# A change to a kernel

A Trainium2 kernel in raw Bass. Each change is traced through the code before it is run; then its result is given, and at the end why.

## The inputs

From the reference program:

~~~python
kernel_name = 'mk_xattn_ffn_d2_seqx_r8_1f17cd'
~~~

The reference program's inputs, by name, type and shape:

~~~text
x: float32 [8, 128, 512]
ctx_4096: float32 [8, 128, 512]
mask_1x1xSxS2_ff0: float32 [1, 1, 128, 128]
L0_xattn_Wq: float32 [512, 512]
L0_xattn_bq: float32 [512]
L0_xattn_Wk: float32 [512, 512]
L0_xattn_bk: float32 [512]
L0_ffn_W: float32 [512, 512]
L0_ffn_b: float32 [512]
L0_ffn_A: float32 [64, 512]
L0_ffn_B: float32 [512, 64]
L0_ffn_gate_w: float32 [4, 512]
L0_ffn_gate_b: float32 [4]
L1_xattn_q_proj_w: float32 [4096, 512]
L1_xattn_k_proj_w: float32 [1024, 512]
L1_xattn_v_proj_w: float32 [1024, 512]
L1_xattn_o_proj_w: float32 [512, 4096]
L1_xattn_q_norm_w: float32 [128]
L1_xattn_k_norm_w: float32 [128]
L1_ffn_gate_w: int32 [512, 1792]
L1_ffn_gate_z: int32 [4, 1792]
L1_ffn_gate_s: float32 [4, 1792]
L1_ffn_up_w: int32 [512, 1792]
L1_ffn_up_z: int32 [4, 1792]
L1_ffn_up_s: float32 [4, 1792]
L1_ffn_down_w: int32 [1792, 512]
L1_ffn_down_z: int32 [14, 512]
L1_ffn_down_s: float32 [14, 512]
~~~

## The kernel

This version passes the check below. Parts that the changes do not touch are left out, as marked.

~~~python
from contextlib import ExitStack
import concourse.bass as bass
from concourse import mybir
F32 = mybir.dt.float32
F32R = mybir.dt.float32r
I32 = mybir.dt.int32
ALU = mybir.AluOpType
ACT = mybir.ActivationFunctionType
AX_X = mybir.AxisListType.X
P = 128
T = 8
HALF = T // 2
D = 512
KT = D // P
TOK = T * P
NKV = 8
REP = 4
RANKS = (8, 16, 32, 64)
# ... lines 19 to 27 left out
WQ0, WKEY, WFFN, WVAL = 12, 16, 24, 28
WGRP = 36
# ... lines 30 to 33 left out
STEPS = NKV * T
DONE = T + STEPS
BODY = 2 * T
def cross_attention_ffn(nc, x, ctx, ctxT, wk0, wq0, bqk, wkey, wffn, wval, agT, bTb, gate_b, norm_w, mask,
                        wqo, ffn_w, ffn_z, ffn_s, out):
    with ExitStack() as stack:
        def sb(name, shape, dt=F32):
            return stack.enter_context(nc.sbuf_tensor(name, shape, dt))
        def sem(name):
            return stack.enter_context(nc.semaphore(name))
        resid = sb("resid", [P, T, D])
        xnT_hi = sb("xnT_hi", [P, KT, TOK], F32R)
        xnT_lo = sb("xnT_lo", [P, KT, TOK], F32R)
        split = sb("split", [P, 4, 2 * KT * D], F32R)
        kv = sb("kv", [P, 2 * T * KT * 2 * P])
        raw = sb("raw", [P, 2, D])
        tb = sb("tb", [P, 2 * D])
        land = sb("land", [P, 2, 2 * D])
        headT = sb("headT", [P, D])
# ... lines 53 to 59 left out
        ident = sb("ident", [P, P])
        mask_sb = sb("mask_sb", [P, P])
        mhalf = sb("mhalf", [P, T])
        eps = sb("eps", [P, T])
        eps_sum = sb("eps_sum", [P, REP])
        bias = sb("bias", [P, 2 * KT])
        nw = sb("nw", [P, 2])
        wqk = sb("wqk", [P, 1])
# ... lines 68 to 75 left out
        ssq = sb("ssq", [P, 2, REP])
        msq = sb("msq", [P, 2, REP])
        rms = sb("rms", [P, 4, REP])
        nmax = sb("nmax", [P, T])
        rsum = sb("rsum", [P, T])
        rinv = sb("rinv", [P, T])
        sc = sb("sc", [P, T, NR])
# ... lines 83 to 88 stand in the diff
            return raw[:, i, :] if i < 2 else land[:, 1, (i - 2) * D:(i - 1) * D]
        QUART = KT * TOK
        q0T = kv[:, 0:QUART].rearrange("p (m n) -> p m n", m=KT)
        k0T = kv[:, QUART:2 * QUART].rearrange("p (m n) -> p m n", m=KT)
        ctxn = kv[:, 2 * QUART:3 * QUART].rearrange("p (b n) -> p b n", b=T)
        xnT32 = kv[:, 3 * QUART:4 * QUART].rearrange("p (m n) -> p m n", m=KT)
        o = 2 * QUART
        hs = kv[:, o:o + T * RMAX].rearrange("p (b n) -> p b n", b=T)
        hmT = kv[0:RMAX + 1, o + T * RMAX:o + T * RMAX + TOK]
# ... lines 98 to 104 stand in the diff
        def unit_raw(par, which):
            a = (2 * par + which) * UW
            return kv[:, a:a + UW]
        def gated(par):
            a = 4 * UW + par * TOK
            return kv[:, a:a + TOK]
        accT = kv[:, 2 * QUART:3 * QUART].rearrange("p (c n) -> p c n", c=KT)
        upped, tmp_a, tmp_b, tmp_c = (kv[:, 3 * QUART + k * TOK:3 * QUART + (k + 1) * TOK] for k in range(4))
        hidden = tb[:]
        def unit_w(par, part):
            return split[:, 1 - par, part * D:(part + 1) * D]
        def unit_h(par, part):
            a = (2 * par + part) * TOK
            return split[:, 2:4, :].rearrange("p b n -> p (b n)")[:, a:a + TOK]
        def wbuf(b, part):
            return split[:, b, part * KT * D:(part + 1) * KT * D].rearrange("p (m n) -> p m n", m=KT)
        def ctxT_half(h, part):
            return wbuf(2 + h, part)
# ... lines 123 to 129 stand in the diff
                k, h = c // 3, c % 3 - 1
                if h < 0:
                    return wbuf(0, part)[:, k, :]
                return ctxT_half(h, part)[:, k, :]
            if c < WKEY:
                return wbuf(1, part)[:, c - WQ0, :]
            if c < WFFN:
                return wbuf((c - WKEY) // KT, part)[:, c % KT, :]
            if c < WVAL:
                return wbuf(0, part)[:, c - WFFN, :]
            if c < WGRP:
                return wbuf(1 - (c - WVAL) // KT, part)[:, c % KT, :]
            g, k = divmod(c - WGRP, 2 * KT)
            return wbuf((WQ_BUF if k < KT else WO_BUF)[g % 2], part)[:, k % KT, :]
        def chunk_raw(c):
            if c < FIRST:
                return kv[:, 3 * QUART + c * D:3 * QUART + (c + 1) * D]
            return raw_slot(c % RING)
        p0T = (headT, prob)
        def as32(ap):
            return ap.bitcast(F32)
        def heads(ap):
            return ap.rearrange("p (h n) -> p h n", h=REP)
        def over(col, n):
            return col.unsqueeze(2).to_broadcast([P, col.shape[1], n])
        def tile(t):
            return slice(t * P, (t + 1) * P)
# ... lines 157 to 166 stand in the diff
            return land[:, c % 2, :].rearrange("p (b s h a) -> p b s h a", b=KT, s=2, h=REP)[:, :, which]
        def by_head(ap):
            return ap.rearrange("p (h b a) -> p b h a", h=REP, b=KT)
        pair = [stack.enter_context(nc.psum_tensor(f"pair{i}", [P, 2 * D], F32)) for i in range(4)]
        bank = [pair[i // 2][:, i % 2 * D:(i % 2 + 1) * D] for i in range(8)]
# ... lines 172 to 178 left out
        s_wqk = sem("wqk_ready")
# ... lines 180 to 192 left out
        s_xlo = sem("ln_lo")
# ... lines 194 to 201 left out
        s_pe0 = sem("probs0_copied")
        s_pv0 = sem("pv0")
        s_at0 = sem("attended0")
        s_ka = sem("key_product")
        s_ks = sem("key_squares")
# ... lines 207 to 214 stand in the diff
        s_one = sem("ones_row")
        s_he = sem("lora_copied")
        s_w = sem("ffn0_product")
        s_add = sem("resid_added")
# ... lines 219 to 226 left out
        s_qt = sem("q_copied")
        s_bw = sem("blocks_written")
        s_br = sem("blocks_landed")
        s_c = sem("scores")
# ... lines 231 to 268 left out
        def lo_done(eng, c):
            if isinstance(c, int) and c < WQ0 and c % 3:
                eng.wait_ge(s_loc, c - c // 3)
            elif isinstance(c, int) and c < WQ0:
                eng.wait_ge(s_lo, c // 3 + 1)
            elif isinstance(c, int) and c < WGRP + KT:
                eng.wait_ge(s_lo, c - WQ0 + KT + 1)
            elif isinstance(c, int) and c == WGRP + POOL_EARLY:
                eng.wait_ge(s_lo, WGRP + KT - WQ0 + KT + 1)
            elif isinstance(c, int) and c < WGRP + LATE:
                eng.wait_ge(s_elo, c - WGRP - KT + 1 - (c > WGRP + POOL_EARLY))
            else:
                eng.wait_ge(s_lo, c - WQ0 + KT + 1 - (LATE - KT - 1))
        def at(p, k):
            return k if p is None else BODY * p + k
# ... lines 284 to 293 left out
        LAST = UNITS - 1
# ... lines 295 to 320 left out
        def _(sp):
            def load(c, src):
                if c >= FIRST + RING:
                    lo_done(sp, c - RING)
                sp.dma_start(chunk_raw(c), src).then_inc(s_first[c] if c < FIRST else s_raw[c % RING], 16)
            for k in range(KT):
                load(3 * k, wk0[k])
                for h in range(2):
                    load(3 * k + 1 + h, ctxT[k, :, h * D:(h + 1) * D])
                if k in (1, 2):
                    half = slice(HALF * (k - 1), HALF * k)
                    sp.dma_start(resid[:, half, :], x[half].rearrange("b p d -> p b d")).then_inc(s_x[k - 1], 16)
# ... lines 333 to 348 stand in the diff
                lo_done(sp, WGRP + n - (2 if n >= KT + 2 else KT))
                sp.dma_start(raw[:, n % 2, :], wqo[n]).then_inc(s_wq[n % 2], 16)
            def bounce_columns(c):
                return slice(0 if c < STEPS else P, 2 * P if c >= PLAG else P)
            def bounce_write(c):
                cols = bounce_columns(c)
                if c < STEPS:
                    sp.wait_ge(s_tq, c + 1)
                if c >= PLAG:
                    sp.wait_ge(s_tp, c - PLAG + 1)
                if c >= 2:
                    sp.wait_ge(s_br, 16 * (c - 1))
                for quad in range(KT):
                    rows = slice(32 * quad, 32 * (quad + 1))
                    sp.dma_start(scr[c % 2][:, :, quad, cols].rearrange("d e c -> e d c"),
                                 tb[rows, :].rearrange("e (d c) -> e d c", d=KT)[:, :, cols]).then_inc(s_bw, 16)
            def bounce_read(c):
                cols = bounce_columns(c)
                sp.wait_ge(s_bw, 16 * KT * (c + 1))
                if c >= 2:
                    sp.wait_ge(s_qt, min(c - 1, STEPS))
                if c >= PLAG + 2:
                    sp.wait_ge(s_ptl, c - PLAG - 1)
                sp.dma_start(land[:, c % 2, :].rearrange("p (b c) -> p b c", b=KT)[:, :, cols],
                             scr[c % 2].rearrange("d e b c -> (d e) b c")[:, :, cols]).then_inc(s_br, 16)
# ... lines 374 to 387 left out
            def load_part(i, par, which):
                src = (ffn_w[i], ffn_z[bass.ds(i, 1), :].to_broadcast([P, UW]))[which]
                sp.dma_start(unit_raw(par, which).bitcast(I32), src).then_inc(s_uw[par], 16)
            for j in range(-LEAD, STEPS - 2):
# ... lines 392 to 398 stand in the diff
                    sp.wait_ge(s_uu, 2 * p + u + 1)
                    sp.wait_ge(s_ud, 2 * p + u + 1)
                    for which in range(2):
                        load_part(2 * p + u + 2, u, which)
            for t in range(T):
                by_pool = sum(k <= t for k in OUT_POOL)
                if t in OUT_POOL:
                    sp.wait_ge(s_po, by_pool)
                else:
                    sp.wait_ge(s_add, DONE + t + 1 - by_pool)
                sp.dma_start(out[t], resid[:, t, :]).then_inc(s_out, 16)
            sp.wait_ge(s_out, 16 * T)
        @block.gpsimd
        def _(pool):
            pool.memset(ident[:], 0.0).then_inc(s_const, 1)
            pool.memset(mhalf[:], -0.5).then_inc(s_const, 1)
# ... lines 415 to 417 left out
            pool.affine_select(out=ident[:], in_=ident[:], compare_op=ALU.not_equal, fill=1.0, base=0,
# ... lines 419 to 424 left out
            def ln_rstd(k, h):
                n = 2 * k + h
                first, end = LN_GROUPS[h] if k == 3 else (HALF * h, HALF * (h + 1))
                cols, size = slice(first, end), end - first
                pool.wait_ge(s_ag, T * k + end)
                pool.tensor_tensor(veps[:, cols], mv[:, cols, 1], eps[:, 0:size], ALU.add).then_inc(s_ve, 1)
                pool.wait_ge(s_ve, n + 1)
                pool.tensor_tensor(rstd[:, cols], veps[:, cols], mhalf[:, 0:size], ALU.pow).then_inc(s_rstd, 1)
            def rms_of(par, n, s_in, s_mid, s_done):
# ... lines 434 to 440 stand in the diff
            lo(3 * 2)
            lo(3 * 3)
            ln_rstd(0, 1)
            for c in range(WQ0, WFFN):
                lo(c)
            for m in range(2 * T):
                rms_of(m % 2, m + 1, s_ks, s_km, s_kr)
                if m in (1, 3):
                    ln_rstd(1, m // 2)
                if T + 1 <= m < T + 1 + KT:
                    lo(WFFN + m - (T + 1))
            for c in range(WVAL, WVAL + 2 * KT):
# ... lines 453 to 455 left out
            for c in range(WGRP, WGRP + KT):
                lo(c)
            def sub(i, p, cols, done):
                n, par = unit_at(p, i), i % 2
                turn = n // 2 if p is None else p + i // 2
                zero = unit_raw(par, 1)[:, cols].bitcast(I32)
                pool.wait_ge(s_uw[par], 32 * (turn + 1))
                pool.tensor_tensor(zero, unit_raw(par, 0)[:, cols].bitcast(I32), zero, ALU.subtract).then_inc(done, 1)
# ... lines 464 to 469 left out
            def hidden_lo(i, p):
                n, par = unit_at(p, i), i % 2
                pool.wait_ge(s_hh, n + 1)
                pool.tensor_tensor(unit_h(par, 1), hidden, as32(unit_h(par, 0)), ALU.subtract).then_inc(s_hl, 1)
# ... lines 474 to 493 left out
            def weight_lo(n, p):
                pool.wait_ge(s_wh, at(p, n) - KT + 1)
                pool.tensor_tensor(chunk_dst(WGRP + n, 1), raw[:, n % 2, :], as32(chunk_dst(WGRP + n, 0)),
                                   ALU.subtract).then_inc(s_lo, 1)
            def step(j, p):
# ... lines 499 to 505 left out
                if valid(j + LEAD - 1):
# ... lines 507 to 509 left out
                    pool.tensor_tensor(msq[:, i % 2, :], ssq[:, i % 2, :], eps_sum[:], ALU.add).then_inc(s_ms, 1)
# ... lines 511 to 513 left out
                    pool.tensor_tensor(rms[:, i % 4, :], msq[:, i % 2, :], mhalf[:, 0:REP], ALU.pow).then_inc(s_rr, 1)
# ... lines 515 to 577 left out
        def _(act):
            def hi(c):
# ... lines 580 to 584 left out
                act.activation(chunk_dst(c, 0), chunk_raw(c), ACT.Copy).then_inc(s_hi, 1)
            def ln_hi(k, t, keep=False):
# ... lines 587 to 589 left out
                if keep:
                    act.activation(xnT32[:, :, tile(t)], src, ACT.Copy)
                act.activation(xnT_hi[:, :, tile(t)], src, ACT.Copy).then_inc(s_xhi, 1)
            for c in range(WQ0):
# ... lines 594 to 596 left out
            hi(WQ0)
            act.wait_ge(s_small, 80)
            for n in range(4 * KT):
# ... lines 600 to 607 left out
                if 1 <= n < KT:
                    hi(WQ0 + n)
                if 2 * KT <= n < 3 * KT:
                    hi(WKEY + n - 2 * KT)
            for c in range(WKEY + KT, WFFN):
                hi(c)
            p0 = norm[:].rearrange("p a n -> p (a n)")
            for b in range(T):
                act.wait_ge(s_nm0, b // HALF + 1)
                act.activation(p0[:, tile(b)], bank[4 + b // HALF][:, tile(b % HALF)], ACT.Exp,
                               bias=nmax[:, b:b + 1], scale=SCALE0, accum_out=rsum[:, b:b + 1]).then_inc(s_ex0, 1)
            for h in range(2):
                act.wait_ge(s_pt0, HALF * (h + 1))
                act.activation(p0T[h][:], bank[h][:], ACT.Copy).then_inc(s_pe0, 1)
            def squares(src, par, s_done):
                for h in range(REP):
# ... lines 624 to 646 stand in the diff
                if c == WVAL:
                    act.wait_ge(s_ka, 2 * T)
                hi(c)
            for h in range(2):
                act.wait_ge(s_ht, HALF * (h + 1))
                act.activation(hmT[0:RMAX, h * D:(h + 1) * D], bank[4 + h][0:RMAX, :], ACT.Copy).then_inc(s_he, 1)
            act.wait_ge(s_w, T)
            for c in range(WVAL + KT, WGRP):
                hi(c)
            def copy_values(m):
                act.wait_ge(s_v, m + 1)
                vb, t = divmod(m, T)
                act.activation(val[:, t * NKV * P + vb * D:t * NKV * P + (vb + 1) * D], bank[6 + m % 2][:],
                               ACT.Copy).then_inc(s_ve1, 1)
            for m in range(T + 3):
# ... lines 662 to 664 left out
                for c in ((WGRP, WGRP + 1, WGRP + 2), (WGRP + 3,))[m - T + 1] if T - 1 <= m <= T else ():
                    hi(c)
            def weight_hi(n, p):
                turn = (n - KT) // 2 + 1 if p is None else BODY // 2 * p + (n - KT) // 2 + 1
# ... lines 669 to 676 left out
                act.activation(chunk_dst(WGRP + n, 0), raw[:, n % 2, :], ACT.Copy).then_inc(s_wh, 1)
            def step(j, p):
                def valid(k):
                    return 0 <= k and (p is not None or k < STEPS)
                if valid(j):
# ... lines 682 to 684 left out
                    act.activation(aoT_hi[:], bank[6][:], ACT.Copy).then_inc(s_ah, 1)
                if valid(j + LEAD - 1):
# ... lines 687 to 692 left out
                    for h in range(REP):
# ... lines 694 to 700 left out
                if p is not None or 0 <= j < STEPS - 10:
                    weight_hi(10 + j, p)
                if valid(j + LEAD - 1):
                    i = j + LEAD - 1
# ... lines 705 to 711 stand in the diff
                    if i >= 1 or p is not None:
                        act.wait_ge(s_e, at(p, i))
                    act.activation(vcur_hi[:], val[:, bass.ds(g * P + (i % T) * NKV * P, P)], ACT.Copy)\
                        .then_inc(s_vh, 1)
# ... lines 716 to 718 left out
                if valid(j + 2):
# ... lines 720 to 723 left out
                    act.activation(by_head(probT_hi[:]), landed(i + PLAG, 1), ACT.Copy).then_inc(s_pt, 1)
                if valid(j + 4):
# ... lines 726 to 729 left out
                    for h in range(REP):
# ... lines 731 to 733 left out
            def ready(i, p, cols, part, done):
                act.activation(unit_w(i % 2, part), unit_raw(i % 2, 1)[:, cols].bitcast(I32), ACT.Copy).then_inc(done, 1)
# ... lines 736 to 754 left out
            with act.Fori(0, STEPS // BODY - 1) as p:
                for j in range(WARM, WARM + BODY):
                    step(j, p)
            for j in range(STEPS - BODY + WARM, STEPS):
# ... lines 759 to 779 left out
            def first(h, which):
# ... lines 781 to 783 left out
                for k in range(2):
                    act.wait_ge(s_it, 2 * KT * h + KT * which + k + 1)
                    act.activation((dst, tmp)[k][:, half(h)], bank[src[k]][:], ACT.Copy,
                                   scale=gu_s[:, 0, KT * which + k:KT * which + k + 1]).then_inc(s_ta, 1)
            def silu(i, p, cols=slice(0, TOK)):
                act.activation(gated(i % 2)[:, cols], gated(i % 2)[:, cols], ACT.Silu).then_inc(s_si, 1)
            def take(i, p, pos, dst, scale):
                act.wait_ge(s_it, item(unit_at(p, i), pos))
                act.activation(dst, pair[pos % 4][:], ACT.Copy, scale=scale).then_inc(s_ta, 1)
            def hidden_hi(i, p):
                n, par = unit_at(p, i), i % 2
                act.wait_ge(s_hm, n + 2)
                act.activation(unit_h(par, 0), hidden, ACT.Copy).then_inc(s_hh, 1)
            def unit(i, p):
                n, par = unit_at(p, i), i % 2
# ... lines 799 to 851 left out
            def last_hi(h):
                act.wait_ge(s_hm, UNITS + 1 + h)
                act.activation(unit_h(LAST % 2, 0)[:, half(h)], hidden[:, half(h)], ACT.Copy).then_inc(s_hh, 1)
# ... lines 855 to 859 left out
            act.activation(tmp_b, pair[13 % 4][:], ACT.Copy, scale=down_s[:, 1 - LAST % 2, 3:4]).then_inc(s_ta, 1)
            act.wait_ge(s_ds, UNITS)
            for e, (h, c) in enumerate(((0, 0), (0, 3), (1, 0))):
# ... lines 863 to 865 left out
                act.activation((tmp_a if c == 0 else tmp_c)[:, half(h)], bank[last_bank(c, h)][:], ACT.Copy,
                               scale=down_s[:, LAST % 2, c:c + 1]).then_inc(s_ta, 1)
            for e, t in enumerate(OUT_POOL):
                act.wait_ge(s_ot, t + 1)
                act.activation(out_tmp(e), bank[out_bank(t)][:], ACT.Copy).then_inc(s_oc, 1)
        @block.vector
        def _(dve):
            def ln_tile_stats(t):
                dve.bn_stats(st[:, t, :], resid[:, t, :]).then_inc(s_st, 1)
            def ln_stats(k, h, first=None, end=None, done=0):
                first, end = HALF * h if first is None else first, HALF * (h + 1) if end is None else end
                for t in range(first + done, end):
                    ln_tile_stats(t)
                ln_aggr(k, first, end)
            def ln_aggr(k, first, end):
                for t in range(first, end):
                    dve.wait_ge(s_st, T * k + t + 1)
                    dve.bn_aggr(mv[:, t, :], st[:, t, :]).then_inc(s_ag, 1)
            def ln_norm(k, t):
                n = T * k + t
                group = [h for h, (first, _) in enumerate(LN_GROUPS) if t >= first][-1] if k == 3 else t // HALF
# ... lines 887 to 889 left out
                dve.tensor_scalar(ln_buf(k, t), resid[:, t, :], mv[:, t, 0:1], rstd[:, t:t + 1],
                                  ALU.subtract, ALU.mult).then_inc(s_xn, 1)
            def ln_lo(k, t):
                n = T * k + t
                dve.wait_ge(s_xhi, n + 1)
                dve.tensor_tensor(xnT_lo[:, :, tile(t)], ln_bank(k, t)[:].rearrange("p (m n) -> p m n", m=KT),
                                  as32(xnT_hi[:, :, tile(t)]), ALU.subtract).then_inc(s_xlo, 1)
# ... lines 897 to 910 left out
            dve.tensor_tensor(wqk[:], nw[:, 0:1], nw[:, 1:2], ALU.mult).then_inc(s_wqk, 1)
# ... lines 912 to 915 left out
            for h in range(2):
                cols = slice(HALF * h, HALF * (h + 1))
                dve.wait_ge(s_sc0, HALF * (h + 1))
                dve.tensor_reduce(rinv[:, cols], heads(bank[4 + h][:]), AX_X, ALU.max).then_inc(s_mx0, 1)
                dve.wait_ge(s_mx0, h + 1)
                dve.tensor_scalar(nmax[:, cols], rinv[:, cols], -SCALE0, None, ALU.mult).then_inc(s_nm0, 1)
            dve.wait_ge(s_nm0, 2)
            for h in range(2):
                cols = slice(HALF * h, HALF * (h + 1))
                dve.wait_ge(s_ex0, HALF * (h + 1))
# ... lines 926 to 940 stand in the diff
                                         in1=resid[:, b, :], op0=ALU.mult, op1=ALU.add).then_inc(s_at0, 1)
            for m in range(2, 2 * T + 1):
# ... lines 943 to 952 stand in the diff
                if m == 4:
                    ln_stats(1, 1, done=2)
                if m == 6:
                    dve.memset(hmT[RMAX:RMAX + 1, :], 1.0).then_inc(s_one, 1)
                if 5 <= m < 5 + T:
                    ln_lo(1, m - 5)
            for h in range(2):
                cols = slice(HALF * h, HALF * (h + 1))
                src = bank[6 + h][:, 0:HALF * (RMAX + NR)].rearrange("p (b n) -> p b n", b=HALF)
                dve.wait_ge(s_h, HALF * (h + 1))
                dve.tensor_copy(hs[:, cols, :], src[:, :, 0:RMAX])
                dve.tensor_tensor(sc[:, cols, :], src[:, :, RMAX:RMAX + NR],
# ... lines 965 to 974 left out
            for r in range(1, NR):
                rows = slice(RANKS[r - 1], RANKS[r])
                dve.tensor_tensor(hs[:, :, rows], hs[:, :, rows],
                                  ind[:, :, r - 1:r].to_broadcast([P, T, RANKS[r] - RANKS[r - 1]]), ALU.mult)\
# ... lines 979 to 993 left out
            def early_lo(n):
                dve.wait_ge(s_wh, n - KT + 1)
                dve.tensor_tensor(chunk_dst(WGRP + n, 1), raw[:, n % 2, :], as32(chunk_dst(WGRP + n, 0)),
                                  ALU.subtract).then_inc(s_elo, 1)
            def step(j, p):
                def valid(k):
                    return 0 <= k and (p is not None or k < STEPS)
                if valid(j + 3):
# ... lines 1002 to 1004 left out
                    dve.reciprocal(rinv[:, 0:REP], rsum[:, 0:REP]).then_inc(s_ri, 1)
# ... lines 1006 to 1010 left out
                if valid(j + 3):
# ... lines 1012 to 1014 left out
                    dve.transpose(blocks_of(1), split32(prob[:])).then_inc(s_tp, 1)
                if valid(j + LEAD):
# ... lines 1017 to 1020 left out
                    dve.transpose(blocks_of(0), split32(bank[i % 2][:])).then_inc(s_tq, 1)
                if valid(j + 4):
                    i = j + 4
                    n = at(p, i)
                    dve.wait_ge(s_c, n + 1)
                    dve.wait_ge(s_rr, n + 1)
                    for h in range(REP):
                        cur = bank[2 + i % 2][:, tile(h)]
# ... lines 1029 to 1064 left out
            def take(i, p, pos, dst, scale, acc, in_place=False):
                cur = pair[pos % 4][:]
# ... lines 1067 to 1070 left out
            def take_down(i, p, pos, c, first):
                n = unit_at(p, i)
                owner = n - (1 if pos > 4 else 2)
                scale = down_s[:, (i - (1 if pos > 4 else 2)) % 2, c:c + 1]
                dve.wait_ge(s_ds, owner + 1)
                if first:
                    dve.wait_ge(s_it, item(n, pos))
                    dve.tensor_scalar(accT[:, c, :], pair[pos % 4][:], scale, None, ALU.mult).then_inc(s_tv, 1)
                else:
                    take(i, p, pos, accT[:, c, :], scale, accT[:, c, :])
            def times_silu(i, cols, src, done):
                dve.tensor_tensor(hidden[:, cols], src, gated(i % 2)[:, cols], ALU.mult).then_inc(s_hm, 1)
            def unit(i, p):
                n, par = unit_at(p, i), i % 2
                g = gated(par)
                def scale(k):
# ... lines 1087 to 1111 left out
            def first_take(h, k, src, dst, in_place=False):
                which = 0 if dst is not upped else 1
                dve.wait_ge(s_it, 2 * KT * h + KT * which + k + 1)
                cur = bank[src][:]
# ... lines 1116 to 1129 left out
            g0 = gated(0)
# ... lines 1131 to 1150 left out
            def last_sum(h):
                cur = bank[2 * (10 % 4) + h][:]
# ... lines 1153 to 1155 left out
                dve.scalar_tensor_tensor(out=cur, in0=cur, scalar=gu_s[:, LAST % 2, 2 * KT - 1:2 * KT],
                                         in1=upped[:, half(h)], op0=ALU.mult, op1=ALU.add).then_inc(s_u3, 1)
# ... lines 1158 to 1170 left out
            dve.scalar_tensor_tensor(out=accT[:, 2, :], in0=pair[12 % 4][:], scalar=down_s[:, 1 - LAST % 2, 2:3],
                                     in1=accT[:, 2, :], op0=ALU.mult, op1=ALU.add).then_inc(s_tv, 1)
            dve.wait_ge(s_ds, UNITS)
            for h, c in ((0, 1), (0, 2), (1, 3), (1, 1), (1, 2)):
# ... lines 1175 to 1179 left out
                dve.scalar_tensor_tensor(out=dst, in0=bank[last_bank(c, h)][:], scalar=down_s[:, LAST % 2, c:c + 1],
                                         in1=dst, op0=ALU.mult, op1=ALU.add).then_inc(s_tv, 1)
# ... lines 1182 to 1187 left out
        def _(pe):
            def three(dst, l_hi, l_lo, r_hi, r_lo, first, last):
                pe.matmul(dst, l_hi, r_hi, start=first, stop=False)
                pe.matmul(dst, l_hi, r_lo, start=False, stop=False)
                return pe.matmul(dst, l_lo, r_hi, start=False, stop=last)
            def ln_transpose(k, t):
# ... lines 1194 to 1199 left out
                elif k == 3 and t >= HALF:
                    pe.wait_ge(s_xlo, n - 3)
                elif n >= 2 and not (k == 3 and t < HALF):
                    pe.wait_ge(s_xlo, n - 1)
                for m in range(KT):
                    done = pe.transpose(ln_bank(k, t)[:, tile(m)], ln_buf(k, t)[:, tile(m)], ident[:])
                done.then_inc(s_xt, 1)
            pe.wait_ge(s_const, 5)
            def kq0(n, k):
# ... lines 1209 to 1212 left out
                done = three(bank[KQ_BANK[n % 6]][:], wbuf(is_q, 0)[:, k, tile(m)], wbuf(is_q, 1)[:, k, tile(m)],
# ... lines 1214 to 1216 left out
            for k in range(KT):
                lo_done(pe, 3 * k)
                lo_done(pe, 3 * k + 1)
                for n in (0, 2, 4, 1, 3, 5) if k == 0 else range(6):
                    if n == 1:
                        lo_done(pe, 3 * k + 2)
# ... lines 1223 to 1227 left out
            for n in range(6, 4 * KT):
                if n == 2 * KT:
                    lo_done(pe, WKEY - 1)
                    pe.wait_ge(s_xlo, T)
# ... lines 1232 to 1238 left out
                    done = pe.matmul(bank[4 + b // HALF][:, tile(b % HALF)], q0T[:, m, tile(b)], k0T[:, m, tile(b)],
                                     start=(m == 0), stop=(m == KT - 1))
                done.then_inc(s_sc0, 1)
            def keys(m):
# ... lines 1243 to 1252 stand in the diff
            p0 = norm[:].rearrange("p a n -> p (a n)")
            for b in range(T):
                pe.wait_ge(s_ex0, b + 1)
                pe.transpose(bank[b // HALF][:, tile(b % HALF)], p0[:, tile(b)], ident[:]).then_inc(s_pt0, 1)
            keys(1)
# ... lines 1258 to 1263 stand in the diff
                          start=True, stop=True).then_inc(s_pv0, 1)
            def dense(t):
# ... lines 1266 to 1291 stand in the diff
                    c = (t % HALF) * (RMAX + NR)
                    done = pe.matmul(bank[6 + t // HALF][:, c:c + RMAX + NR], xnT32[:, k, tile(t)], ag_sb[:, k, :],
                                     start=(k == 0), stop=(k == KT - 1))
# ... lines 1295 to 1301 stand in the diff
            for t in range(T):
                pe.transpose(bank[4 + t // HALF][0:RMAX, tile(t % HALF)], hs[:, t, :], ident[:]).then_inc(s_ht, 1)
            pe.wait_ge(s_he, 1)
            pe.wait_ge(s_one, 1)
# ... lines 1306 to 1308 left out
            for t in range(HALF, T):
                pe.wait_ge(s_add, t - HALF + 1)
                dense(t)
                routed(t)
            def values(m):
                vb, t = divmod(m, T)
                if t == 0:
                    lo_done(pe, WVAL + KT * (vb + 1) - 1)
                if m >= 2:
                    pe.wait_ge(s_ve1, m - 1)
                for k in range(KT):
                    done = three(bank[6 + m % 2][:], ctxT_tile(t, 0, k), ctxT_tile(t, 1, k),
# ... lines 1321 to 1330 left out
            def first(h, which, k, b):
                product(bank[b][:], unit_w(0, which)[:, tile(k)], xnT_hi[:, k, half(h)], xnT_lo[:, k, half(h)])\
                    .then_inc(s_it, 1)
            def both(i, p, q, kind, k):
                par = i % 2
                for h in range(2):
                    if kind in "GU":
                        w, r_hi, r_lo = unit_w(par, 0 if kind == "G" else 1), xnT_hi[:, k, half(h)], xnT_lo[:, k, half(h)]
                    else:
                        w, r_hi, r_lo = unit_w(par, 2), unit_h(par, 0)[:, half(h)], unit_h(par, 1)[:, half(h)]
# ... lines 1341 to 1349 left out
            def unit(i, p):
                n = unit_at(p, i)
                for pos, (kind, k) in enumerate(ORDER):
# ... lines 1353 to 1375 left out
                    if kind == "D" and k == 0:
                        pe.wait_ge(s_ud, n)
                        pe.wait_ge(s_hl, n)
                    both(i - {"G": 0, "U": 0, "D": 1, "E": 2}[kind], p, pos % 4, kind, k)
            def step(j, p):
# ... lines 1381 to 1384 left out
                if valid(j + LEAD):
                    i = j + LEAD
                    n, t = at(p, i), i % T
                    if t == 0:
                        lo_done(pe, WGRP + n + KT - 1)
                    if i == T and p is None:
                        lo_done(pe, WGRP + LATE - 1)
                    if i < T and p is None:
                        pe.wait_ge(s_xlo, 2 * T + t + 1)
# ... lines 1394 to 1397 left out
                    for k in range(KT):
                        done = three(bank[i % 2][:], xnT_hi[:, k, tile(t)], xnT_lo[:, k, tile(t)],
                                     wbuf(b, 0)[:, k, :], wbuf(b, 1)[:, k, :], k == 0, k == KT - 1)
                    done.then_inc(s_a, 1)
                for m in VALUES_AT.get(j, ()) if p is None and j < -2 else ():
                    values(m)
# ... lines 1404 to 1416 stand in the diff
                    n = at(p, i)
                    if i == 0 and p is None:
                        pe.wait_ge(s_ve1, 2 * T - 1)
                    pe.wait_ge(s_ptl, n + 1)
# ... lines 1421 to 1423 left out
                    three(bank[6][:], vcur_hi[:], vcur_lo[:], probT_hi[:], probT_lo[:], True, True)\
# ... lines 1425 to 1430 left out
                if valid(j):
                    n, t = at(p, j), j % T
                    if t == 0:
                        lo_done(pe, WGRP + n + 2 * KT - 1)
# ... lines 1435 to 1439 left out
                    for h in range(REP):
                        done = three(bank[7][:], aoT_hi[:, tile(h)], aoT_lo[:, tile(h)],
                                     wbuf(b, 0)[:, h, :], wbuf(b, 1)[:, h, :], h == 0, h == REP - 1)
# ... lines 1443 to 1446 left out
                if p is None and j == STEPS - 2:
                    pe.wait_ge(s_ex, STEPS)
                    pe.wait_ge(s_ug, 1)
                    pe.wait_ge(s_xlo, 3 * T + HALF)
                    for k in range(KT):
                        first(0, 0, k, k)
            for j in range(-LEAD, WARM):
                step(j, None)
            with pe.Fori(0, STEPS // BODY - 1) as p:
                for j in range(WARM, WARM + BODY):
                    step(j, p)
            for j in range(STEPS - BODY + WARM, STEPS):
# ... lines 1459 to 1462 left out
            first(0, 1, 0, 6)
            ln_transpose(3, T - 2)
            for k in range(1, 3):
                pe.wait_ge(s_xlo, 3 * T + HALF + k)
                first(0, 1, k, 3 + k)
            ln_transpose(3, T - 1)
            pe.wait_ge(s_ta, 3)
            first(0, 1, 3, 6)
            pe.wait_ge(s_xlo, 4 * T)
            for k, b in enumerate((1, 2, 3, 7)):
# ... lines 1473 to 1476 left out
                first(1, 0, k, b)
            for k, b in enumerate((0, 4, 5, 6)):
# ... lines 1479 to 1484 left out
                first(1, 1, k, b)
# ... lines 1486 to 1510 left out
            for t in range(T):
# ... lines 1512 to 1516 left out
                for c in range(KT):
                    done = pe.transpose(bank[out_bank(t)][:, tile(c)], accT[:, c, tile(t)], ident[:])
                done.then_inc(s_ot, 1)
def _program(nc, shapes):
    args = {n: nc.dram_tensor(f"in_{n}_dram", s, d, kind="ExternalInput").ap() for n, s, d in shapes}
    args["out"] = nc.dram_tensor("out_0_dram", (T, P, D), F32, kind="ExternalOutput").ap()
    cross_attention_ffn(nc, **args)
def kernel(**inputs):
# ... lines 1525 to 1528 left out
    def rows(w):
        return w.T
    def blocks(w, n):
        return w.reshape(-1, P, w.shape[1] // n, n).transpose(2, 0, 1, 3)
    def units(w):
        return w.reshape(KT, P, UNITS, P).transpose(2, 1, 0, 3).reshape(UNITS, P, D)
    def unit_rows(w):
        return w.reshape(KT, UNITS, P).transpose(1, 0, 2).reshape(UNITS, D)
    laid = {
        "x": a["x"],
        "ctx": a["ctx_4096"],
        "ctxT": a["ctx_4096"].reshape(TOK, D).T.reshape(KT, P, TOK),
        "wk0": rows(a["L0_xattn_Wk"]).reshape(KT, P, D),
        "wq0": rows(a["L0_xattn_Wq"]).reshape(KT, P, D),
        "bqk": np.concatenate([a["L0_xattn_bq"].reshape(KT, P).T, a["L0_xattn_bk"].reshape(KT, P).T], 1),
        "wkey": blocks(rows(a["L1_xattn_k_proj_w"]), D).reshape(2 * KT, P, D),
        "wffn": rows(a["L0_ffn_W"]).reshape(KT, P, D),
        "wval": blocks(rows(a["L1_xattn_v_proj_w"]), D).reshape(2 * KT, P, D),
        "agT": rows(np.concatenate([a["L0_ffn_A"], a["L0_ffn_gate_w"]], 0))
            .reshape(KT, P, RMAX + NR).transpose(1, 0, 2),
        "bTb": np.concatenate([rows(a["L0_ffn_B"]), a["L0_ffn_b"][None]], 0),
        "gate_b": a["L0_ffn_gate_b"][None],
        "norm_w": np.stack([a["L1_xattn_q_norm_w"], a["L1_xattn_k_norm_w"]], 1),
        "mask": a["mask_1x1xSxS2_ff0"][0, 0],
        "wqo": np.concatenate([blocks(rows(a["L1_xattn_q_proj_w"]), D),
                               rows(a["L1_xattn_o_proj_w"]).reshape(NKV, REP, P, D)], 1).reshape(-1, P, D),
        "ffn_w": np.concatenate([units(a["L1_ffn_gate_w"]), units(a["L1_ffn_up_w"]),
                                 a["L1_ffn_down_w"].reshape(UNITS, P, D)], 2),
        "ffn_z": np.concatenate([unit_rows(a["L1_ffn_gate_z"]), unit_rows(a["L1_ffn_up_z"]),
                                 a["L1_ffn_down_z"]], 1),
        "ffn_s": np.concatenate([a["L1_ffn_gate_s"].reshape(KT, UNITS, P).transpose(2, 1, 0),
                                 a["L1_ffn_up_s"].reshape(KT, UNITS, P).transpose(2, 1, 0),
                                 a["L1_ffn_down_s"].reshape(UNITS, KT, P).transpose(2, 0, 1)], 2),
# ... lines 1562 to 1567 left out
~~~

## The check

Each version is built for the chip and then run in the instruction-level simulator with its race detector on. The run must end, and the outputs must be finite and agree with the reference within bounds. A version can fail by a data race, a semaphore race, a deadlock, NaN or inf, wrong values, a read of memory that it has not written, or a refusal by the build. The simulator fills memory that was never written with NaN and refuses most reads of bytes that still belong to an earlier tile.

## Change 1, to the kernel above

~~~diff
--- before.py
+++ after.py
@@ -83,6 +83,7 @@
         pmax = sb("pmax", [P, T, NR])
         ind = sb("ind", [P, T, NR - 1])
         scr = nc.dram_tensor("block_bounce", (2, KT, 32, KT, 2 * P), F32, kind="Internal").ap()
+        key_scr = nc.dram_tensor("key_bounce", (4, KT, 32, KT, P), F32, kind="Internal").ap()
         norm = tb[:].rearrange("p (a n) -> p a n", a=2)
         score, sq = land[:, 0, 0:D], land[:, 0, D:2 * D]
         def raw_slot(i):
@@ -98,7 +99,12 @@
         o += T * RMAX + TOK
         btb_sb = kv[0:RMAX + 1, o:o + D]
         ag_sb = kv[:, o + D:o + D + KT * (RMAX + NR)].rearrange("p (m n) -> p m n", m=KT)
-        keyT = kv[:, 0:2 * QUART]
+        def key_tile(m, e):
+            pairs = kv[:, 0:2 * QUART].rearrange("p (g t b c) -> p g t b c", g=NKV // 2, t=T, b=KT)
+            return pairs[:, m // T * 2 + e, m % T]
+        def key_columns(pr, e, t):
+            cols = kv[:, bass.ds(pr * 2 * TOK + t * 2 * P, 2 * P)]
+            return cols.rearrange("p (b c) -> p b c", b=KT)[:, :, e * 32:(e + 1) * 32]
         val = kv[:, 2 * QUART:4 * QUART]
         UW = 3 * D
         GATE, UP, DOWN = (slice(k * D, (k + 1) * D) for k in range(3))
@@ -123,7 +129,8 @@
         def ctxT_tile(t, part, k):
             return ctxT_half(t // HALF, part)[:, k, (t % HALF) * P:(t % HALF + 1) * P]
         KQ_BANK = (0, 1, 2, 3, 6, 7)
-        PV_BANK = (2, 3, 4, 5)
+        PV_BANK = (2, 3, 0, 1)
+        KEY_BANK = (6, 7, 4, 5)
         WQ_BUF, WO_BUF = (1, 0), (2, 3)
         def chunk_dst(c, part):
             if c < WQ0:
@@ -157,10 +164,14 @@
         def ln_buf(k, t):
             return kv[:, 2 * QUART + t * D:2 * QUART + (t + 1) * D] if k == 3 else (headT, score)[t % 2][:]
         def ln_bank(k, t):
-            return bank[(4, 5, 0, 1, 4, 5, 7, 0)[t] if k == 3 else 4 + t % 2]
+            return bank[(4, 5, 0, 1, 4, 5, 7, 0)[t] if k == 3 else (2 if k == 1 else 4) + t % 2]
         LN_GROUPS = ((0, HALF), (HALF, HALF + 2), (HALF + 2, T - 1), (T - 1, T))
         def split32(ap):
             return ap.rearrange("p (h d e) -> p d h e", h=REP, d=KT)
+        def turned(m):
+            return tb[:, m % 2 * D:(m % 2 + 1) * D]
+        def by_block(ap):
+            return ap.rearrange("p (d h a) -> p d h a", d=KT, h=REP)
         def blocks_of(which):
             return tb[:].rearrange("p (d s h a) -> p d s h a", d=KT, s=2, h=REP)[:, :, which]
         def landed(c, which):
@@ -207,8 +218,9 @@
         s_km = sem("key_meansq")
         s_kr = sem("key_rms")
         s_kn = sem("key_normed")
-        s_kt = sem("key_transposed")
-        s_ke = sem("key_copied")
+        s_kt = sem("key_blocks_turned")
+        s_kw = [sem("key_blocks_written0"), sem("key_blocks_written1")]
+        s_kl = [sem("key_landed0"), sem("key_landed1")]
         s_h = sem("lora_down_product")
         s_rt = sem("routing_chain")
         s_ht = sem("lora_transposed")
@@ -333,16 +345,42 @@
             for dst, src in ((bias, bqk), (nw, norm_w), (mask_sb, mask), (gb, gate_b.to_broadcast([P, NR])),
                              (gds, ffn_s)):
                 sp.dma_start(dst[:], src).then_inc(s_small, 16)
-            for c in range(WQ0, WGRP):
-                w, c0 = [(w, c0) for w, c0 in ((wq0, WQ0), (wkey, WKEY), (wffn, WFFN), (wval, WVAL))
-                         if c >= c0][-1]
-                load(c, w[c - c0])
+            def weights(first, end):
+                for c in range(first, end):
+                    w, c0 = [(w, c0) for w, c0 in ((wq0, WQ0), (wkey, WKEY), (wffn, WFFN), (wval, WVAL))
+                             if c >= c0][-1]
+                    load(c, w[c - c0])
+            for c in range(WQ0, WFFN + KT):
+                weights(c, c + 1)
                 if c == WKEY - 1:
                     sp.dma_start(ctxn, ctx.rearrange("b p d -> p b d")).then_inc(s_ctxn, 16)
                 if c == WFFN - 1:
                     sp.wait_ge(s_pv0, T)
                     sp.dma_start(ag_sb, agT).then_inc(s_lora, 16)
                     sp.dma_start(btb_sb, bTb).then_inc(s_lora, 16)
+            def key_write(m):
+                sp.wait_ge(s_kt, m + 1)
+                if m >= 4:
+                    sp.wait_ge(s_kl[m % 2], 32 * (m // 2 - 1))
+                for quad in range(KT):
+                    sp.dma_start(key_scr[m % 4][:, :, quad, :].rearrange("d e c -> e d c"),
+                                 turned(m)[32 * quad:32 * (quad + 1), :].rearrange("e (d c) -> e d c", d=KT))\
+                        .then_inc(s_kw[m % 2], 16)
+            def key_read(m):
+                sp.wait_ge(s_kw[m % 2], 16 * KT * (m // 2 + 1))
+                for e in range(2):
+                    sp.dma_start(key_tile(m, e), key_scr[m % 4].rearrange("d e b c -> (d e) b c")[:, :, e * 64:(e + 1) * 64])\
+                        .then_inc(s_kl[m % 2], 16)
+            key_write(0)
+            key_write(1)
+            key_read(0)
+            for m in range(3, 2 * T + 2):
+                if m <= 2 * T:
+                    key_write(m - 1)
+                key_read(m - 2)
+                if T + 4 <= m < T + 4 + KT:
+                    weights(WVAL + m - T - 4, WVAL + m - T - 3)
+            weights(WVAL + KT, WGRP)
             for k in range(KT):
                 load(WGRP + k, wqo[k])
             def group_chunk(n):
@@ -392,7 +430,7 @@
                 step(j)
                 if j in FIRST_UNITS:
                     par, which = FIRST_UNITS[j]
-                    sp.wait_ge(s_c, T * -(-(par + 1) * 2 * UW // TOK))
+                    sp.wait_ge(s_c, BODY * -(-(par + 1) * 2 * UW // (2 * TOK)))
                     load_part(par, par, which)
             with sp.Fori(0, UNITS // 2 - 1) as p:
                 for u in range(2):
@@ -434,7 +472,7 @@
                 pool.wait_ge(s_in, n)
                 pool.tensor_tensor(msq[:, par, :], ssq[:, par, :], eps[:, 0:REP], ALU.add).then_inc(s_mid, 1)
                 pool.wait_ge(s_mid, n)
-                pool.tensor_tensor(rms[:, par, :], msq[:, par, :], mhalf[:, 0:REP], ALU.pow).then_inc(s_done, 1)
+                pool.tensor_tensor(rms[:, (n - 1) % 4, :], msq[:, par, :], mhalf[:, 0:REP], ALU.pow).then_inc(s_done, 1)
             for k in range(2):
                 lo(3 * k)
             ln_rstd(0, 0)
@@ -624,23 +662,15 @@
                     done = act.activation(sq[:, tile(h)], src[:, tile(h)], ACT.Square, scale=float(P) ** -0.5,
                                           accum_out=ssq[:, par, h:h + 1])
                 done.then_inc(s_done, 1)
-            act.wait_ge(s_wqk, 1)
-            for m in range(2 * T + 2):
-                if m < 2 * T:
-                    act.wait_ge(s_ka, m + 1)
-                    if m >= 2:
-                        act.wait_ge(s_kr, m - 1)
-                    if m >= 1:
-                        act.wait_ge(s_ks, m)
-                    squares(bank[6 + m % 2], m % 2, s_ks)
+            for m in range(2 * T):
+                act.wait_ge(s_ka, m + 1)
+                if m >= 2:
+                    act.wait_ge(s_kr, m - 1)
+                if m >= 1:
+                    act.wait_ge(s_ks, m)
+                squares(bank[KEY_BANK[m % 4]], m % 2, s_ks)
                 if 5 <= m < 5 + T:
                     ln_hi(1, m - 5, keep=True)
-                if m >= 2:
-                    n = m - 2
-                    act.wait_ge(s_kt, n + 1)
-                    g0 = REP * (n // T)
-                    act.activation(keyT.rearrange("p (g n) -> p g n", g=NKV)[:, g0:g0 + REP, tile(n % T)],
-                                   heads(bank[2 + n % 2][:]), ACT.Copy, scale=wqk[:, 0:1]).then_inc(s_ke, 1)
                 if T + 1 <= m < T + 1 + KT:
                     hi(WFFN + m - (T + 1))
             for c in range(WVAL, WVAL + KT):
@@ -705,7 +735,9 @@
                     act.wait_ge(s_br, 16 * (at(p, i) + 1))
                     if p is not None or i >= 1:
                         act.wait_ge(s_c, at(p, i))
-                    act.activation(by_head(headT[:]), landed(i, 0), ACT.Copy).then_inc(s_qt, 1)
+                    if i == 0 and p is None:
+                        act.wait_ge(s_wqk, 1)
+                    act.activation(by_head(headT[:]), landed(i, 0), ACT.Copy, scale=wqk[:, 0:1]).then_inc(s_qt, 1)
                 if valid(j + 2):
                     i = j + 2
                     g = i // T if p is None else 2 * p + i // T
@@ -926,15 +958,20 @@
                 dve.reciprocal(rinv[:, cols], rsum[:, cols]).then_inc(s_ri0, 1)
             def key_norm(n):
                 dve.wait_ge(s_kr, n + 1)
+                cur = heads(bank[KEY_BANK[n % 4]][:])
+                dve.tensor_tensor(cur, cur, over(rms[:, n % 4, :], P), ALU.mult).then_inc(s_kn, 1)
+            def key_turn(n):
+                dve.wait_ge(s_kn, n + 1)
                 if n == 0:
                     dve.wait_ge(s_pt0, T)
                 if n >= 2:
-                    dve.wait_ge(s_kt, n - 1)
-                dve.tensor_tensor(heads(norm[:, n % 2, :]), heads(bank[6 + n % 2][:]), over(rms[:, n % 2, :], P),
-                                  ALU.mult).then_inc(s_kn, 1)
+                    dve.wait_ge(s_kw[n % 2], 16 * KT * (n // 2))
+                dve.transpose(by_block(turned(n)), split32(bank[KEY_BANK[n % 4]][:])).then_inc(s_kt, 1)
             for b in range(T):
                 if b % HALF == 0:
                     key_norm(b // HALF)
+                if b % HALF == 2:
+                    key_turn(b // HALF)
                 dve.wait_ge(s_ri0, b // HALF + 1)
                 dve.wait_ge(s_pv0, b + 1)
                 dve.scalar_tensor_tensor(out=resid[:, b, :], in0=bank[PV_BANK[b % 4]][:], scalar=rinv[:, b:b + 1],
@@ -943,10 +980,12 @@
                 if m == 2:
                     dve.wait_ge(s_at0, T)
                     ln_stats(1, 0)
+                if m >= 3:
+                    key_norm(m - 1)
                 if 3 <= m < 3 + T:
                     ln_norm(1, m - 3)
                 if m >= 3:
-                    key_norm(m - 1)
+                    key_turn(m - 1)
                 if m == 3:
                     ln_tile_stats(HALF)
                     ln_tile_stats(HALF + 1)
@@ -1243,10 +1282,10 @@
                 kb, t = divmod(m, T)
                 if t == 0:
                     lo_done(pe, WKEY + KT * (kb + 1) - 1)
-                if m >= 2:
-                    pe.wait_ge(s_kn, m - 1)
+                if m >= len(KEY_BANK):
+                    pe.wait_ge(s_kt, m - len(KEY_BANK) + 1)
                 for k in range(KT):
-                    done = three(bank[6 + m % 2][:], ctxT_tile(t, 0, k), ctxT_tile(t, 1, k),
+                    done = three(bank[KEY_BANK[m % 4]][:], ctxT_tile(t, 0, k), ctxT_tile(t, 1, k),
                                  wbuf(kb, 0)[:, k, :], wbuf(kb, 1)[:, k, :], k == 0, k == KT - 1)
                 done.then_inc(s_ka, 1)
             keys(0)
@@ -1258,6 +1297,8 @@
             pe.wait_ge(s_ctxn, 16)
             for b in range(T):
                 pe.wait_ge(s_pe0, b // HALF + 1)
+                if b == 3:
+                    pe.wait_ge(s_pe0, 2)
                 if b >= 4:
                     pe.wait_ge(s_at0, b - 3)
                 pe.matmul(bank[PV_BANK[b % 4]][:], p0T[b // HALF][:, tile(b % HALF)], ctxn[:, b, :],
@@ -1266,26 +1307,17 @@
                 for k in range(KT):
                     three(bank[t % 4][:], xnT_hi[:, k, tile(t)], xnT_lo[:, k, tile(t)],
                           wbuf(0, 0)[:, k, :], wbuf(0, 1)[:, k, :], k == 0, False)
-            for m in range(2, 2 * T + 2):
-                if m < 2 * T:
-                    keys(m)
-                else:
-                    if m == 2 * T:
-                        lo_done(pe, WVAL - 1)
-                    dense(m - 2 * T)
+            for m in range(2, 2 * T):
+                keys(m)
                 if 4 <= m < 4 + T:
                     ln_transpose(1, m - 4)
-                if m >= 2:
-                    n = m - 2
-                    if n == 0:
-                        pe.wait_ge(s_at0, T)
-                    pe.wait_ge(s_kn, n + 1)
-                    if n >= 2:
-                        pe.wait_ge(s_ke, n - 1)
-                    for h in range(REP):
-                        done = pe.transpose(bank[2 + n % 2][:, tile(h)], norm[:, n % 2, tile(h)], ident[:])
-                    done.then_inc(s_kt, 1)
+            lo_done(pe, WVAL - 1)
+            pe.wait_ge(s_at0, T)
+            for t in range(2):
+                pe.wait_ge(s_xlo, T + t + 1)
+                dense(t)
             pe.wait_ge(s_lora, 32)
+            pe.wait_ge(s_kt, 2 * T)
             pe.wait_ge(s_xlo, 2 * T)
             for t in range(T):
                 for k in range(KT):
@@ -1295,7 +1327,6 @@
                 done.then_inc(s_h, 1)
             def routed(t):
                 pe.matmul(bank[t % 4][:], hmT[:, tile(t)], btb_sb, start=False, stop=True).then_inc(s_w, 1)
-            pe.wait_ge(s_ke, 2 * T)
             for t in range(2, HALF):
                 dense(t)
             pe.wait_ge(s_rt, 3 + NR + NR - 1)
@@ -1404,13 +1435,16 @@
                 if valid(j + 4):
                     i = j + 4
                     n, t = at(p, i), i % T
-                    g = i // T if p is None else 2 * p + i // T
+                    if i == 0 and p is None:
+                        for par in range(2):
+                            pe.wait_ge(s_kl[par], 32 * T)
+                    pr = i // BODY if p is None else p + i // BODY
+                    cols = key_columns(pr, i // T % 2, t)
                     pe.wait_ge(s_qt, n + 1)
                     if p is not None or i >= 2:
                         pe.wait_ge(s_ex, n - 1)
                     for h in range(REP):
-                        done = pe.matmul(bank[2 + i % 2][:, tile(h)], headT[:, tile(h)],
-                                         keyT[:, bass.ds(g * TOK + t * P, P)], start=True, stop=True)
+                        done = pe.matmul(bank[2 + i % 2][:, tile(h)], headT[:, tile(h)], cols, start=True, stop=True)
                     done.then_inc(s_c, 1)
                 def attend():
                     i = j + 1
~~~

### Trace

1. The hunks in diff order.
- New DRAM tensor `key_scr`: 4 slots, each (KT, 32, KT, P).
- `keyT` becomes `key_tile` and `key_columns`, over kv[:, 0:2*QUART].
- `PV_BANK` becomes (2,3,0,1). `KEY_BANK` = (6,7,4,5) is new.
- `ln_bank` for k == 1 moves to banks 2 and 3. `turned` is two halves of tb. `by_block` is a view.
- Semaphores: `s_ke` goes; `s_kt` now counts turned blocks; pairs `s_kw` and `s_kl` are new.
- SP: weight loads are split; `key_write` and `key_read` are added.
- The SP wait on `s_c` before the first units changes.
- Pool: `rms` is indexed modulo 4.
- ACT: the key copy goes; `wqk` scales the headT copy instead.
- DVE: `key_norm` works in place in PSUM; `key_turn` is added.
- PE: `keys` uses four banks and waits on `s_kt`; PV gains a wait; the key transposes go; the score matmul takes `key_columns`.

2. Is the key layout right? `split32` reads column h*128+d*32+e. The transpose swaps e with a token index a inside a 32-partition quadrant and writes `by_block` (d,h,a). `key_scr[slot][d,e,quad,(h a)]` is read back as "(d e) b c", so the partition is feature d*32+e, b is the token quadrant and c = h*32+a. `key_tile` splits 8192 columns by 4*8*4, so c = 64, that is two heads; the source slice e*64 is [128,4,64], the same shape. For m = 9, e = 1: pair 3, tile 1. `key_columns` starts at pr*2048 + t*256, matching those strides, and takes 32 columns of each b: N = 128, token order quad*32+a. With i = 8g+t, i//16 is the pair and i//8%2 the head in it. Partitions come from dim 0 alone. The values agree.

3. Is `wqk` equivalent on the query side? headT has the feature on its partitions, so a [P,1] scale multiplies each term of the contraction by the same factor as before. `s_wqk` is now waited on at i == 0, before its first use.

4. Do the new banks collide? PV b = 2 uses bank 0, copied by the first `s_pe0`; b = 3 uses bank 1, and `pe.wait_ge(s_pe0, 2)` covers it. b = 4 reuses bank 2 after `s_at0` ≥ 1. `keys(2)` writes bank 4 after PE has waited for `s_ex0` = 8, so the softmax reads there are over. `keys(4)` takes bank 6 after `s_kt` ≥ 1, which completes the read of bank 6 by turn 0. `ln_transpose(1, ...)` uses banks 2 and 3 on data normalised after `dve.wait_ge(s_at0, T)`. The LoRA products in 6 and 7 have `pe.wait_ge(s_kt, 2 * T)`.

5. Does rms or the in-place norm race? rms slot m%4 is rewritten after `s_ks` m+1, which needs `keys(m)`, which needs turn m-4, which needs `s_kn` m-3. ACT's squares of bank m finish before `s_kr` m+1, and `key_norm` waits for that. Turn n waits for its own norm. These orders hold.

6. Is tb reused safely? Turn 0 waits `s_pt0` = 8, so p0 has been read. Turn n ≥ 2 waits `s_kw[n%2]` ≥ 64*(n//2). For n = 4 that is 128: writes 0 and 2, four DMAs each. Write 4 cannot be issued before turn 4, so 128 is everything issued and the wait is exact. After key 15, the WGRP loads stand on SP behind the `s_kw` waits in `key_read(14)` and `key_read(15)`, and the first query projection needs those chunks. So the later tb blocks follow.

7. Is `key_read`'s wait exact? `key_read(m)` waits 64*(m//2+1) on `s_kw[m%2]`. At that point writes are issued through m+1, so of m's parity through m only. For m = 2 the value is 128 and the issued total is 128. Exact. Its destination overlaps q0T and k0T, whose last readers finished before the softmax chain that `s_pt0` closes.

8. Is `key_write`'s reuse wait exact? Its lines are `if m >= 4:` and `sp.wait_ge(s_kl[m % 2], 32 * (m // 2 - 1))`. SP order, as printed: write 0, write 1, read 0; trip 3: write 2, read 1; trip 4: write 3, read 2; trip 5: write 4. Write 4 waits for `s_kl[0]` ≥ 32. Already issued on `s_kl[0]`: read 0 (two DMAs, 32) and read 2 (two DMAs, 32), 64 in all. So by the count on `s_kl[0]` alone 32 could come partly or wholly from read 2.

9. Does another line make read 0 finish before read 2 starts? Read 2 waits `s_kw[0]` ≥ 128. That follows write 2, `s_kt` ≥ 3, turn 2, whose own wait is `s_kw[0]` ≥ 64: write 0 landed, not read 0. `keys(2)`, its squares, rms and norm never wait on `s_kl`. The only other printed wait on `s_kl` is PE's 32*T at the first score. No printed wait on `s_kl` stands between read 0 and read 2.

10. Does sharing the SP queue order them? The Trainium skill's page on DMA bandwidth and descriptors states that completion is not FIFO per issuing engine, and that two DMAs in flight on one semaphore can let a lower threshold pass before the earlier one has landed. So by itself it does not. If nothing else orders them, the wait at write 4 can be met by different increments, and write 4 may then overwrite slot 0 while read 0 is still reading it.

11. Middle and last trips: write 9 waits `s_kl[1]` ≥ 96 with reads 1, 3, 5, 7 issued, 128 in all. Write 15 waits 192 with reads through 13 issued, 224. Every wait from m = 4 is one read short of the issued total. By contrast, `s_kw` in steps 6 and 7 is always exact.

12. Remaining places. The first-unit waits become 16*ceil(3072/2048) = 32 and 16*ceil(6144/2048) = 48, which cover pairs 0–1 and 0–2, that is columns 0:4096 and 0:6144; each raw area lies inside. `FIRST_UNITS` is left out, so whether 32 arrives in time for SP cannot be told. The WVAL loads in trips 12–15 wait for lo of WFFN chunks, which Pool does at m = 9–12: no cycle. PE's 32*T = 256 per parity is the full total.

13. Weighing: layout, banks and tb hold. The likely fault is the `s_kl` wait in `key_write`, first met at m = 4. That wait comes first, and the possible overwrite of `key_scr` slot 0 would follow from it. The forecast is a semaphore race, with a data race on `key_scr` as the nearest alternative report.

Verdict before the run: it fails with a semaphore race (chance of passing: 17 in 100).

### Result

The version passed the check. It also gave the right result on a Trainium2 chip.

## Why change 1 passed

A near version failed with a data race:

~~~text
RaceCondition: Single-core race (core 0)
WRITE(rms) without proper synchronization with prior op READ(rms) which is DVE instruction #82, but this WRITE is only synchronized with DVE instructions through #81.
Prior Instruction I-3968 : DVE TensorTensor wait:S[key_rms]>=5 out=[dt.float32@pair3_set:[[1024, 128], [1, 512]]] in=[dt.float32@pair3_set:[[1024, 128], [1, 512]], dt.float32@rms_set:[[16, 128], [1, 4], [0, 128]]] op=AluOpType.mult  update:S[key_normed]++1
[cut]
~~~

From that version to this one (the hunks that bear on the fault; 6 others are left out):

~~~diff
--- before.py
+++ after.py
@@ -473,5 +473,5 @@
                 pool.tensor_tensor(msq[:, par, :], ssq[:, par, :], eps[:, 0:REP], ALU.add).then_inc(s_mid, 1)
                 pool.wait_ge(s_mid, n)
-                pool.tensor_tensor(rms[:, par, :], msq[:, par, :], mhalf[:, 0:REP], ALU.pow).then_inc(s_done, 1)
+                pool.tensor_tensor(rms[:, (n - 1) % 4, :], msq[:, par, :], mhalf[:, 0:REP], ALU.pow).then_inc(s_done, 1)
             for k in range(2):
                 lo(3 * k)
@@ -960,5 +960,5 @@
                 dve.wait_ge(s_kr, n + 1)
                 cur = heads(bank[KEY_BANK[n % 4]][:])
-                dve.tensor_tensor(cur, cur, over(rms[:, n % 2, :], P), ALU.mult).then_inc(s_kn, 1)
+                dve.tensor_tensor(cur, cur, over(rms[:, n % 4, :], P), ALU.mult).then_inc(s_kn, 1)
             def key_turn(n):
                 dve.wait_ge(s_kn, n + 1)
~~~

The tightest reuse is `rms`. `keys(m)` waits `s_kt` ≥ m-3, so Pool can reach `rms_of` for product m with only turn m-4 known done. Turn m-4 waits `s_kn` ≥ m-3, so norm m-4 is done; by that wait alone, norms m-3 to m-1 may still be pending. Four slots fit that exactly: `rms[:, (n - 1) % 4, :]` is written and `rms[:, n % 4, :]` read, so slot m%4 was last read by norm m-4.

The near version kept two slots, `par` and `n % 2`. Its message names DVE #82, waiting `key_rms` ≥ 5: that is `key_norm(4)`, in bank 6 of pair3. The write that overtakes it is product 6, the next on slot 0 after product 4, whose write norm 4 waits for: `keys(6)` waits `s_kt` ≥ 3, which covers norm 2 and not norm 4. With four slots product 6 writes slot 2, and slot 0 waits for product 8, behind turn 4.

The rule, from code and message: a rotating buffer needs as many slots as the producer may lead its reader. The original was protected by two key banks, with `keys(m)` waiting `s_kn` ≥ m-1, so norm m-2 was done.

The trace in hindsight. Step 13, drawn from steps 8 to 11, went wrong as a forecast. The counts in those steps recount correctly: `sp.wait_ge(s_kl[m % 2], 32 * (m // 2 - 1))` asks 32 at m = 4 with 64 issued. What was assumed is that nothing orders read 0 before read 2. But read 2 waits `s_kw[0]` ≥ 128, which takes all of write 2, and write 2 follows read 0 on the SP queue, with 32 rows against 128 both on 16 engines; each engine's increment lands only after its earlier writes, so read 0 is over before read 2 is issued.

The Trainium skill's DMA page says that completion is not FIFO per issuing engine, and a shared semaphore's lower threshold can pass early, but that is for DMAs in flight together, and read 0 and read 2 are not. Checker and page do not disagree here. One chip run gave the right result. The passing version still has this wait.

Step 5 was right: it counted the `rms` distance that the near version broke. It should have weighed as the main risk.

To carry over. When a product gets more banks and the producer's wait is relaxed to match, recount every small side buffer indexed by the old parity against the new lead. Where a DMA semaphore threshold is one transfer short of the issued total, look for what orders the later transfer after the counted ones, such as a full wait, before it is issued, for a DMA that follows them on the same queue and the same engines; without such an order it is a risk.
